# A change to a kernel

A Trainium2 kernel in raw Bass. Each change is traced through the code before it is run; then its result is given, and at the end why.

## The inputs

From the reference program:

~~~python
kernel_name = 'mk_audio_tower_d1_tok_audfeat512_r4_bc9121'
~~~

The reference program's inputs, by name, type and shape:

~~~text
x: float32 [64, 375, 8]
L0_tok_W: float32 [128, 128]
L0_tok_b: float32 [128]
L0_attn_gamma: float32 [128]
L0_attn_beta: float32 [128]
L0_attn_w_qkv: float32 [128, 384]
L0_attn_res_kernel: float32 [8, 1, 33, 1]
L0_attn_w_out: float32 [128, 128]
L0_attn_b_out: float32 [128]
L0_ffn_gate_w: float32 [128, 8]
L0_ffn_gate_b: float32 [8]
L0_ffn_w1: float32 [8, 128, 256]
L0_ffn_b1: float32 [8, 256]
L0_ffn_w2: float32 [8, 256, 128]
L0_ffn_b2: float32 [8, 128]
~~~

## The kernel

This version passes the check below. Parts that the changes do not touch are left out, as marked.

~~~python
import concourse.bass as bass
from concourse import mybir
from contextlib import ExitStack
F32 = mybir.dt.float32
U32 = mybir.dt.uint32
ALU = mybir.AluOpType
ACT = mybir.ActivationFunctionType
AX = mybir.AxisListType
RMAX = bass.bass_isa.ReduceOp.max
B, L, C = 64, 375, 8
PATCH, STRIDE = 16, 8
D = PATCH * C
NP = (L - PATCH) // STRIDE + 1
HEADS, DH = 8, 16
M = D // 2
PAD = -NP % M
KER = 33
ITERS = 6
EXPERTS, HID = 8, 256
EPS = 1e-5
NS = NP + 1
HALF = 64
BB = 8
UN = BB // 2
BLOCKS = B // BB
TT = 120
TILES = BB * NP // TT
TN = NP // TILES
BT = TILES * TT
BTP = BT + 8
GR = 4
SL = 2 * UN
# ... lines 33 to 42 left out
NG = 4
SLOTS = GR * SL
POINTS = 2 * ITERS
LEAD, TRAIL = (0, 1), (2, 3)
STEPS = BLOCKS * EXPERTS
IDLE = ITERS
BEGIN = ITERS
TAIL = BLOCKS * ITERS
LOOPED = TAIL - BEGIN
CN_ME, CN_MO, CN_ROW, CN_COL, CN_EPS, CN_EPS2, CN_IOTA, CN_W = 128, 129, 130, 131, 132, 133, 134, 144
def wait(eng, sem, value):
    if isinstance(value, int) and value <= 0:
        return
    eng.wait_ge(sem, value)
def wait_apart(eng, met, *waits):
    waits = [(s, v if isinstance(v, int) else eng.to_reg(v)) for s, v in waits]
    eng.wait_ge(*met)
    for s, v in waits:
        wait(eng, s, v)
class Steps:
    def __init__(self, eng, sem, per, met):
        self.eng, self.sem, self.per, self.met, self.base, self.k = eng, sem, per, met, 0, 0
    def start(self, block):
        self.base, self.k = block * self.per, 0
    def done(self, ins, apart=False):
        ins.then_inc(self.sem, 1)
        self.k += 1
        if apart:
            wait_apart(self.eng, self.met, (self.sem, self.base + self.k))
        else:
            self.eng.wait_ge(self.sem, self.base + self.k)
    def end(self):
        assert self.k == self.per, self.k
def tower(nc, x, tok_w, tok_b, gamma, beta, w_qkv, res_k, w_out, b_out, gate_w, gate_b, w1, b1, w2, b2,
          consts, scratch, out):
    ctx = ExitStack()
    with ctx:
        def sb(name, shape, dt=F32):
            return ctx.enter_context(nc.sbuf_tensor(name, shape, dt))
        def sem(name):
            return ctx.enter_context(nc.semaphore(name))
        bank = [ctx.enter_context(nc.psum_tensor(f"bank{i}", [128, 512], F32)) for i in range(8)]
        cn = sb("cn", [128, CN_W])
        ident = cn[:, 0:128]
# ... lines 87 to 94 left out
        kpad = sb("kpad", [HEADS, 2 * NP + 1])
        band = sb("band", [128, HEADS, NS])
        bands = sb("bands", [128, HEADS, NS])
        gw_sb = sb("gw_sb", [D, EXPERTS])
        gb_sb = sb("gb_sb", [128, EXPERTS])
        w1_sb = sb("w1_sb", [D, EXPERTS, HID])
        w2_sb = sb("w2_sb", [128, 2 * EXPERTS, D])
        b1_rows = sb("b1_rows", [2 * EXPERTS, 128])
        b1_sb = sb("b1_sb", [128, 2 * EXPERTS])
        b2_sb = sb("b2_sb", [EXPERTS, D])
        resid = sb("resid", [TT, BLOCKS * TILES, D])
# ... lines 106 to 110 left out
        patT = sb("patT", [D, BTP])
# ... lines 112 to 121 left out
        normT = sb("normT", [D, BB, HALF])
        qeo = sb("qeo", [D, BB, 2, NS])
        kT = sb("kT", [D, BB, NS])
        E = [sb(f"E{i}", [128, SL, NS]) for i in range(2)]
        X = [sb(f"X{i}", [128, SL, HALF]) for i in range(2)]
# ... lines 127 to 139 left out
            return [whole[:, CUT[g]:CUT[g + 1], :] for g in range(NG)]
        P, Q, W, T, PF = part("P"), part("Q"), part("W"), part("T"), part("PF")
        gv = sb("gv", [128, SLOTS, DH])
        bv = sb("bv", [128, UN, D])
        O = sb("O", [128, UN, D])
# ... lines 145 to 151 stand in the diff
        topi = sb("topi", [TT, TILES, 8], U32)
        topf = sb("topf", [TT, TILES, 8])
        oh1 = sb("oh1", [TT, TILES, EXPERTS])
        oh2 = sb("oh2", [TT, TILES, EXPERTS])
        dl = sb("dl", [TT, TILES, EXPERTS])
        ex = sb("ex", [TT, TILES, EXPERTS])
# ... lines 158 to 167 stand in the diff
        s_init, s_psum = sem("s_init"), sem("s_psum")
        s_pat, s_pt, s_patT, s_h, s_h0 = sem("s_pat"), sem("s_pt"), sem("s_patT"), sem("s_h"), sem("s_h0")
        s_mv, s_var, s_rstd, s_x1, s_res = sem("s_mv"), sem("s_var"), sem("s_rstd"), sem("s_x1"), sem("s_res")
        s_nm, s_nt, s_normT = sem("s_nm"), sem("s_nt"), sem("s_normT")
        s_q, s_k, s_v, s_qk, s_vals, s_vx = sem("s_q"), sem("s_k"), sem("s_v"), sem("s_qk"), sem("s_vals"), sem("s_vx")
        s_s, s_sub, s_ex, s_norm, s_x = sem("s_s"), sem("s_sub"), sem("s_ex"), sem("s_norm"), sem("s_x")
        s_mx, s_turner = sem("s_mx"), sem("s_turner")
        s_xt, s_xte, s_g, s_gram, s_cs = sem("s_xt"), sem("s_xte"), sem("s_g"), sem("s_gram"), sem("s_cs")
        s_d1, s_d2, s_hb = sem("s_d1"), sem("s_d2"), sem("s_hb")
        s_den, s_den2, s_lamc, s_dd, s_dmax, s_es = (sem("s_den"), sem("s_den2"), sem("s_lamc"), sem("s_dd"),
                                                      sem("s_dmax"), sem("s_es"))
        s_p0 = [sem(f"s_p0{g}") for g in range(NG)]
        s_p = [sem(f"s_p{g}") for g in range(NG)]
        s_pp = [sem(f"s_pp{g}") for g in range(NG)]
        s_w = [sem(f"s_w{g}") for g in range(NG)]
        s_qs = [sem(f"s_qs{g}") for g in range(NG)]
# ... lines 184 to 189 stand in the diff
        s_mv2, s_var2, s_rstd2, s_xn, s_xnt, s_xnT = (sem("s_mv2"), sem("s_var2"), sem("s_rstd2"), sem("s_xn"),
                                                     sem("s_xnt"), sem("s_xnT"))
        s_gt, s_dl, s_exg, s_wt, s_wtt, s_wT, s_b2, s_acc = (sem("s_gt"), sem("s_dl"), sem("s_exg"), sem("s_wt"),
                                                            sem("s_wtt"), sem("s_wT"), sem("s_b2"), sem("s_acc"))
# ... lines 194 to 200 stand in the diff
        def over_blocks(eng, body):
            body(0)
            with eng.Fori(1, BLOCKS - 1) as blk:
                body(blk)
            body(BLOCKS - 1)
        def turned_of(blk):
            return blk - 1 if 0 <= blk - 1 < BLOCKS else None
        def expert_step(i):
# ... lines 209 to 214 stand in the diff
            return (t // POINTS, t % POINTS // 2, t % 2) if 0 <= t < BLOCKS * POINTS else None
        def rows3(ap, blk, n):
            return ap[:, bass.ds(blk * n, n), :]
        @block.sync
        def _(sp):
            def load_patches(blk):
                wait(sp, s_pt, blk)
                for t in range(TILES):
                    src = bass.AP(tensor=x.tensor, offset=blk * (BB * L * C) + t * (TN * STRIDE * C),
                                  ap=[[L * C, BB], [STRIDE * C, TN], [1, D]])
                    sp.dma_start(pat[:, t, :], src).then_inc(s_pat, 16)
            load_patches(0)
            sp.dma_start(kraw[:, :], res_k.rearrange("h a k b -> h (a k b)")).then_inc(s_kraw, 16)
            load_patches(1)
            sp.wait_ge(s_kpad, 2)
            sp.dma_start(scratch[:, :], kpad[:, :]).then_inc(s_scr, 16)
            sp.wait_ge(s_scr, 16)
            for lo, _ in halves:
                src = bass.AP(tensor=scratch.tensor, offset=0, ap=[[1, NS], [2 * NP + 1, HEADS], [1, NS]])
# ... lines 234 to 266 stand in the diff
            def roots(blk):
                wait_apart(pool, (s_cn, 16), (s_mv, blk + 1), (s_nm, blk))
                pool.tensor_scalar(sd[:, 0, :], mv[:, :, 1], EPS, None, ALU.add).then_inc(s_var, 1)
                pool.tensor_scalar(sd[:, 1, :], mv[:, :, 1], 1.0 + EPS, EPS * EPS, ALU.mult, ALU.add).then_inc(s_var, 1)
                pool.wait_ge(s_var, 2 * blk + 2)
                pool.tensor_tensor(out=rstd[:, :, :], in0=sd[:, :, :], in1=half[:, :, :], op=ALU.pow).then_inc(s_rstd, 1)
            def residual(blk):
                wait_apart(pool, (s_cn, 16), (s_h0, blk + 1), (s_rstd, blk + 1))
                for t in range(TILES):
                    ins = pool.tensor_scalar(x1[:, t, :], h0[:, t, :], mv[:, t, 0:1], rstd[:, 0, t:t + 1],
                                             ALU.subtract, ALU.mult)
                ins.then_inc(s_x1, 1)
                pool.tensor_tensor(out=h0b[:, :, :], in0=h0[:, :, :],
                                   in1=bout_sb[0:TT, :].unsqueeze(1).broadcast_to([TT, TILES, D]),
                                   op=ALU.add).then_inc(s_hb, 1)
                pool.wait_ge(s_hb, blk + 1)
                pool.wait_ge(s_x1, blk + 1)
                pool.tensor_tensor(out=rows3(resid, blk, TILES), in0=h0b[:, :, :], in1=x1[:, :, :],
                                   op=ALU.add).then_inc(s_res, 1)
            def values(blk, g):
                i = blk * GR + g
                pool.wait_ge(s_vals, blk + 1)
                wait(pool, s_g, 2 * i - 2)
                src = vals[:, bass.ds(blk * UN, UN), 2 * DH * g:2 * DH * (g + 1)]
                pool.tensor_copy(XT[g % 2][:, :, 0:DH].rearrange("p (u a) d -> p u a d", a=2),
                                 src.rearrange("p u (a d) -> p u a d", a=2)).then_inc(s_vx, 1)
            def scale_rows(blk, g):
                i = blk * GR + g
                pool.wait_ge(s_norm, i + 1)
                wait(pool, s_xt, i - 1)
                pool.tensor_tensor(out=X[g % 2][:, :, 0:NS], in0=E[g % 2][:, :, :],
                                   in1=ri[g % 2][:, :].unsqueeze(2).broadcast_to([128, SL, NS]),
                                   op=ALU.mult).then_inc(s_x, 1)
                pool.tensor_tensor(out=rowsum[:, bass.ds(i * SL, SL)], in0=rs[g % 2][:, :],
                                   in1=ri[g % 2][:, :], op=ALU.mult).then_inc(s_d2, 1)
            def columns(i, b):
                pool.wait_ge(s_xte, i + 1)
                pool.tensor_copy(colsum[:, bass.ds(i * SL, SL)], XT[b][:, :, NY]).then_inc(s_cs, 1)
            pool.wait_ge(s_init, N_INIT)
# ... lines 306 to 310 left out
            pool.dma_start(gb_sb[:, :], gate_b.partition_broadcast(128)).then_inc(s_wc, 16)
            pool.dma_start(w1_sb[:, :, :], w1.rearrange("e h f -> h e f")).then_inc(s_wc, 16)
            pool.dma_start(w2_sb[:, :, :], w2.rearrange("e (c f) h -> f (e c) h", c=2)).then_inc(s_wc, 16)
            pool.dma_start(b1_rows[:, :], b1.rearrange("e (c f) -> (e c) f", c=2)).then_inc(s_wc, 16)
            pool.dma_start(b2_sb[:, :], b2).then_inc(s_wc, 16)
# ... lines 316 to 333 left out
            def next_p(blk, g):
                lo, hi = blk * SLOTS + CUT[g], blk * SLOTS + CUT[g + 1]
                pool.tensor_tensor(out=P[g], in0=gram[:, lo:hi, DH:NY],
                                   in1=lamc[:, 0:1].unsqueeze(2).broadcast_to([128, hi - lo, NS]),
                                   op=ALU.mult).then_inc(s_p0[g], 1)
            def linear_term(blk, k, g):
                n = blk * ITERS + k
                pool.wait_ge(s_qs[g], n + 1)
                pool.wait_ge(s_w[g], n + 1)
                wait(pool, s_p[g], n)
                pool.tensor_tensor(out=T[g], in0=Q[g], in1=W[g], op=ALU.add).then_inc(s_t[g], 1)
            def root2(blk):
                pool.wait_ge(s_mv2, blk + 1)
                wait(pool, s_xn, blk)
                pool.tensor_scalar(sd2, mv2[:, :, 1], EPS, None, ALU.add).then_inc(s_var2, 1)
# ... lines 349 to 351 left out
            for blk in range(BLOCKS + 2):
                for j in range(POINTS):
# ... lines 354 to 357 left out
                    for g in range(NG):
                        step = step_of(blk, j, g)
                        if step and step[1:] == (ITERS - 1, 0) and step[0] + 1 < BLOCKS:
                            next_p(step[0] + 1, g)
                    if j == 4 and turned_of(blk) is not None:
                        root2(turned_of(blk))
        @block.scalar
        def _(act):
            act.dma_start(cn[:, :], consts).then_inc(s_cn, 16)
            act.dma_start(tokw_sb[:, :], tok_w).then_inc(s_wa, 16)
            act.dma_start(tokb_sb[:, :], tok_b.partition_broadcast(128)).then_inc(s_wa, 16)
# ... lines 369 to 371 left out
            act.dma_start(bout_sb[:, :], b_out.partition_broadcast(128)).then_inc(s_wa, 16)
            act.dma_start(wout_sb[:, :], w_out).then_inc(s_wb, 16)
            def patches(blk):
                act.wait_ge(s_pt, blk + 1)
                wait(act, s_h, blk)
                act.activation(patT[:, 0:BT], bank[0][:, 0:BT], ACT.Copy).then_inc(s_patT, 1)
            def normed(blk):
                act.wait_ge(s_nt, blk + 1)
                wait(act, s_v, blk)
                act.activation(normT[:, :, 1:NS].rearrange("p b (t n) -> p b t n", t=TILES),
                               bank[0][:, 0:BT].rearrange("p (t b n) -> p b t n", t=TILES, b=BB),
                               ACT.Identity, bias=bet_sb[:, 0:1], scale=gam_sb[:, 0:1]).then_inc(s_normT, 1)
            def queries_keys(blk):
                q = bank[2][:, 0:BW].rearrange("p (b n) -> p b n", b=BB)
                act.wait_ge(s_q, blk + 1)
                act.activation(qeo[:, :, 0, :], q, ACT.Copy, scale=cn[:, CN_ME:CN_ME + 1]).then_inc(s_qk, 1)
                act.activation(qeo[:, :, 1, :], q, ACT.Copy, scale=cn[:, CN_MO:CN_MO + 1]).then_inc(s_qk, 1)
                act.wait_ge(s_k, blk + 1)
                act.activation(kT[:, :, :], bank[3][:, 0:BW].rearrange("p (b n) -> p b n", b=BB),
                               ACT.Copy).then_inc(s_qk, 1)
            def values(blk):
                act.wait_ge(s_v, blk + 1)
                act.activation(rows3(vals, blk, UN), bank[0][:, :].rearrange("p (u d) -> p u d", u=UN),
                               ACT.Copy).then_inc(s_vals, 1)
            def exps(i, b):
                act.wait_ge(s_sub, i + 1)
                act.activation(E[b][:, :, :], E[b][:, :, :], ACT.Exp).then_inc(s_ex, 1)
            turned = bank[6][:, 0:SL * NZ].rearrange("p (s n) -> p s n", s=SL)
            def xt_out(i, b):
                act.wait_ge(s_xt, i + 1)
                wait(act, s_cs, i - 1)
                wait(act, s_g, 2 * i - 2)
                act.activation(XT[b][:, :, DH:NY + 1], turned, ACT.Copy,
                               scale=cn[:, CN_ROW:CN_ROW + 1]).then_inc(s_xte, 1)
            def gram_out(i):
                act.wait_ge(s_g, 2 * i + 2)
                to = rows3(gram, i, SL).rearrange("p (s a) n -> p s a n", a=2)
                act.activation(to[:, :, 0, :], bank[7][:, 0:SL // 2 * NY].rearrange("p (s n) -> p s n", n=NY),
                               ACT.Copy).then_inc(s_gram, 1)
                for here, there in swaps:
                    act.activation(to[here, :, 1, :], bank[1][there, 0:SL // 2 * NY].rearrange("p (s n) -> p s n", n=NY),
                                   ACT.Copy).then_inc(s_gram, 1)
            act.wait_ge(s_cn, 16)
            act.wait_ge(s_wa, 16 * N_WA)
            act.wait_ge(s_init, N_FIRST)
# ... lines 417 to 442 left out
            body(BLOCKS - 2, ahead=False)
            body(BLOCKS - 1, more=False, ahead=False)
            last = BLOCKS * GR - 1
            gram_out(last - 1)
            xt_out(last, last % 2)
# ... lines 448 to 454 stand in the diff
                    act.activation(P[g], gram[:, CUT[g]:CUT[g + 1], DH:NY], ACT.Copy,
                                   scale=lamc[:, 0:1]).then_inc(s_p0[g], 1)
            def scaled(blk, k, g):
                n = blk * ITERS + k
                if k == 0:
                    act.wait_ge(s_p0[g], blk + 1)
                else:
                    act.wait_ge(s_p[g], n)
                wait(act, s_t[g], n)
                for to, fro in swaps:
                    ins = act.activation(Q[g][to, :, :], P[g][fro, :, :], ACT.Copy, scale=T_IN)
# ... lines 466 to 473 stand in the diff
                act.activation(xnF[:, 0:BT], bank[4][:, 0:BT], ACT.Copy).then_inc(s_xnF, 1)
            def values_out(blk):
                wait(act, s_r, 2 * blk)
                act.activation(gv[:, :, :], gram[:, blk * SLOTS:(blk + 1) * SLOTS, 0:DH], ACT.Copy).then_inc(s_gv, 1)
                act.activation(bv[:, :, :], vals[:, blk * UN:(blk + 1) * UN, :], ACT.Copy).then_inc(s_gv, 1)
            def gate_exp(blk):
                act.wait_ge(s_dl, blk + 1)
                act.activation(ex[:, :, :], dl[:, :, :], ACT.Exp).then_inc(s_exg, 1)
            def attention_rows(blk):
                act.wait_ge(s_ot, blk + 1)
                act.activation(OT[:, 0:BT].rearrange("p (t b n) -> p b t n", t=TILES, b=BB),
# ... lines 485 to 500 stand in the diff
            for g in LEAD:
                scaled(0, 0, g)
            for blk in range(PASSES):
                c = turned_of(blk)
                for j in range(POINTS):
                    if c is not None and j == 6 and blk < BLOCKS:
                        xn_here(c)
                    for n, g in enumerate((0, 2, 1, 3)):
# ... lines 509 to 517 stand in the diff
                        elif j == 6:
                            if blk == BLOCKS:
                                xn_here(c)
                            xn_out(c)
                        elif j == 8:
# ... lines 523 to 530 stand in the diff
                dve.memset(bk[:, :], 0.0).then_inc(s_psum, 1)
            dve.memset(kpad[:, :], 0.0).then_inc(s_kpad, 1)
            dve.wait_ge(s_kraw, 16)
            dve.wait_ge(s_kpad, 1)
            first = NP - KER // 2
            dve.tensor_copy(kpad[:, first:first + KER], kraw[:, :]).then_inc(s_kpad, 1)
# ... lines 537 to 541 left out
            for a, (lo, hi) in enumerate(halves):
                weight = cn[lo:hi, CN_ROW:CN_ROW + 1]
                dve.tensor_scalar(turner[lo:hi, a * NZ:a * NZ + NS], ident[lo:hi, lo:hi], weight, None,
                                  ALU.mult).then_inc(s_turner, 1)
                dve.tensor_tensor(out=turner[lo:hi, a * NZ + NS:a * NZ + NZ], in0=weight, in1=weight,
                                  op=ALU.mult).then_inc(s_turner, 1)
# ... lines 548 to 555 left out
            def ln_apply(dst, src, m, r):
                for t in range(TILES):
                    ins = dve.tensor_scalar(dst[:, t, :], src(t), m[:, t, 0:1], r[:, t:t + 1],
                                            ALU.subtract, ALU.mult)
                return ins
            def embed(blk):
                a1.start(blk)
                dve.wait_ge(s_h, blk + 1)
                wait(dve, s_res, blk)
                dve.tensor_tensor(out=h0[:, :, :],
                                  in0=bank[2][0:TT, 0:TILES * D].rearrange("p (t d) -> p t d", t=TILES),
                                  in1=tokb_sb[0:TT, :].unsqueeze(1).broadcast_to([TT, TILES, D]),
                                  op=ALU.add).then_inc(s_h0, 1)
                dve.wait_ge(s_h0, blk + 1)
                ln_stats(lambda t: h0[:, t, :], stats, mv, a1).then_inc(s_mv, 1)
            def norms(blk):
                dve.wait_ge(s_rstd, blk + 1)
                wait(dve, s_nt, blk)
                ln_apply(nm, lambda t: h0[:, t, :], mv, rstd[:, 1, :]).then_inc(s_nm, 1)
                a1.end()
            def subtract(i, b):
                S = bank[4 + b][:, 0:BW].rearrange("p (s n) -> p s n", s=SL)
                dve.wait_ge(s_s, i + 1)
                dve.reduce_max(mx[b][:, :], S, AX.X).then_inc(s_mx, 1)
                dve.wait_ge(s_mx, i + 1)
                wait(dve, s_x, i - 1)
                dve.tensor_tensor(out=E[b][:, :, :], in0=S,
                                  in1=mx[b][:, :].unsqueeze(2).broadcast_to([128, SL, NS]),
                                  op=ALU.subtract).then_inc(s_sub, 1)
            def normalise(i, b):
                e = E[b]
                a2.start(i)
                dve.wait_ge(s_ex, i + 1)
                wait(dve, s_d2, i - 1)
                a2.done(dve.reduce_sum(r0[:, :], e[:, :, :], AX.X))
                a2.done(dve.scalar_tensor_tensor(out=rs[b][:, :], in0=e[:, :, 0], scalar=float(PAD - 1),
                                                 in1=r0[:, :], op0=ALU.mult, op1=ALU.add))
# ... lines 593 to 612 left out
            dve.reduce_max(cmax[:, :], colsum[:, :], AX.X).then_inc(s_dmax, 1)
            dve.wait_ge(s_d2, BLOCKS * GR)
            dve.reduce_max(den[:, 1:2], rowsum[:, :], AX.X).then_inc(s_den, 1)
            dve.wait_ge(s_dmax, 1)
            dve.tensor_scalar(den[:, 0:1], cmax[:, :], cn[:, CN_COL:CN_COL + 1], None, ALU.mult).then_inc(s_den, 1)
            dve.wait_ge(s_den2, 1)
            dve.tensor_tensor(out=dprod[:, :], in0=den2[:, 0:1], in1=den2[:, 1:2], op=ALU.mult).then_inc(s_dmax, 1)
            dve.wait_ge(s_dmax, 2)
            dve.reciprocal(drec[:, :], dprod[:, :]).then_inc(s_dmax, 1)
# ... lines 622 to 627 stand in the diff
            def squared(g):
                return bank[g][:, 0:(CUT[g + 1] - CUT[g]) * NS].rearrange("p (s n) -> p s n", n=NS)
            def first_half(blk, k, g):
                n = blk * ITERS + k
                dve.wait_ge(s_qs[g], n + 1)
                dve.wait_ge(s_pp[g], n + 1)
                dve.scalar_tensor_tensor(out=W[g], in0=Q[g], scalar=W_IN, in1=squared(g),
                                         op0=ALU.mult, op1=ALU.subtract).then_inc(s_w[g], 1)
            def second_half(blk, k, g):
                n = blk * ITERS + k
                dve.wait_ge(s_t[g], n + 1)
                dve.wait_ge(s_ww[g], n + 1)
                if k == ITERS - 1:
                    wait(dve, s_r, 2 * blk - (g in LEAD))
                dve.scalar_tensor_tensor(out=(P if k < ITERS - 1 else PF)[g], in0=T[g], scalar=T_OUT, in1=squared(g),
                                         op0=ALU.mult, op1=ALU.subtract).then_inc(s_p[g], 1)
            def h1(blk):
                dve.wait_ge(s_pr, blk + 1)
                r = resid[:, blk * TILES:(blk + 1) * TILES, :]
                dve.tensor_tensor(out=r, in0=bank[4][0:TT, 0:TILES * D].rearrange("p (t d) -> p t d", t=TILES),
                                  in1=r, op=ALU.add).then_inc(s_h1, 1)
            c1 = Steps(dve, s_d3, 1, (s_cn, 16))
            c2 = Steps(dve, s_d4, 8, (s_cn, 16))
            def third_stats(blk):
                c1.start(blk)
                r = resid[:, blk * TILES:(blk + 1) * TILES, :]
                dve.wait_ge(s_h1, blk + 1)
                ln_stats(lambda t: r[:, t, :], stats2, mv2, c1).then_inc(s_mv2, 1)
            def third_norm(blk):
                r = resid[:, blk * TILES:(blk + 1) * TILES, :]
                dve.wait_ge(s_rstd2, blk + 1)
                wait(dve, s_xnt, blk)
                ln_apply(xn, lambda t: r[:, t, :], mv2, rstd2).then_inc(s_xn, 1)
                c1.end()
            def every(ap, n):
                return ap.unsqueeze(2).broadcast_to([TT, TILES, n])
            def gate(blk):
                c2.start(blk)
                dve.wait_ge(s_gt, blk + 1)
                c2.done(dve.tensor_tensor(
                    out=lg[:, :, :], in0=bank[4][0:TT, 0:TILES * EXPERTS].rearrange("p (t e) -> p t e", t=TILES),
                    in1=gb_sb[0:TT, :].unsqueeze(1).broadcast_to([TT, TILES, EXPERTS]), op=ALU.add), True)
# ... lines 670 to 672 left out
                dve.tensor_tensor(out=dl[:, :, :], in0=lg[:, :, :], in1=every(top[:, :, 0], EXPERTS),
# ... lines 674 to 677 left out
            def gate_rest(blk):
                c2.done(dve.tensor_copy(topf[:, :, :], topi[:, :, :]))
                places = cn[0:TT, CN_IOTA:CN_IOTA + EXPERTS].unsqueeze(1).broadcast_to([TT, TILES, EXPERTS])
                dve.tensor_tensor(out=oh1[:, :, :], in0=places, in1=every(topf[:, :, 0], EXPERTS), op=ALU.is_equal)
                c2.done(dve.tensor_tensor(out=oh2[:, :, :], in0=places, in1=every(topf[:, :, 1], EXPERTS),
                                          op=ALU.is_equal))
                c2.done(dve.tensor_tensor(out=oh1[:, :, :], in0=oh1[:, :, :], in1=oh2[:, :, :], op=ALU.add))
                dve.wait_ge(s_exg, blk + 1)
                c2.done(dve.tensor_tensor(out=em[:, :, :], in0=ex[:, :, :], in1=oh1[:, :, :], op=ALU.mult))
                dve.reduce_sum(es[:, :], em[:, :, :], AX.X).then_inc(s_es, 1)
                dve.wait_ge(s_es, blk + 1)
# ... lines 689 to 696 stand in the diff
            def attention_out(blk):
                dve.wait_ge(s_r, 2 * blk + 2)
                dve.tensor_scalar(O[:, :, :].rearrange("p u (g x) -> p g u x", g=GR),
                                  bank[4][:, :].rearrange("p (g u x) -> p g u x", g=GR, u=UN),
                                  1.0 / RHO, None, ALU.mult).then_inc(s_o, 1)
            def add_bias(blk):
                dve.wait_ge(s_b2, blk + 1)
                r = resid[:, blk * TILES:(blk + 1) * TILES, :]
# ... lines 705 to 730 stand in the diff
                    for g in (0, 2, 1, 3):
                        step = step_of(blk, j, g)
                        if step:
# ... lines 734 to 740 stand in the diff
                        elif j == 3:
                            h1(c)
                            third_stats(c)
                        elif j == 5:
                            third_norm(c)
                        elif j == 8:
                            gate(c)
                        elif j == 9:
                            gate_rest(c)
# ... lines 750 to 755 stand in the diff
                return pe.matmul(out, lhsT, rhs, start=start, stop=stop, skip_group_check=True)
            met = (s_cn, 16)
            pe.wait_ge(s_psum, 8)
            pe.wait_ge(s_init, N_FIRST)
            pe.wait_ge(s_cn, 16)
            def patches(blk):
                pe.wait_ge(s_pat, 16 * TILES * blk + 16 * TILES)
                wait(pe, s_vals, blk)
                for t in range(TILES):
                    ins = pe.transpose(bank[0][:, t * TT:(t + 1) * TT], pat[:, t, :], ident[0:TT, 0:TT])
                ins.then_inc(s_pt, 1)
            def embed(blk):
                pe.wait_ge(s_patT, blk + 1)
                wait(pe, s_h0, blk)
                for t in range(TILES):
                    ins = mm(bank[2][:, t * D:(t + 1) * D], patT[:, t * TT:t * TT + 128], tokw_sb[:, :])
                ins.then_inc(s_h, 1)
            def normed(blk):
                pe.wait_ge(s_nm, blk + 1)
                for t in range(TILES):
                    ins = pe.transpose(bank[0][:, t * TT:(t + 1) * TT], nm[:, t, :], ident[0:TT, 0:TT])
                ins.then_inc(s_nt, 1)
            def qkv(blk):
                pe.wait_ge(s_normT, blk + 1)
                rhs = normT[:, :, 0:NS]
                mm(bank[2][:, 0:BW].rearrange("p (b n) -> p b n", b=BB), wqkv_sb[:, 0:D], rhs).then_inc(s_q, 1)
                mm(bank[3][:, 0:BW].rearrange("p (b n) -> p b n", b=BB), wqkv_sb[:, D:2 * D], rhs).then_inc(s_k, 1)
                for u in range(UN):
                    ins = mm(bank[0][:, u * D:(u + 1) * D], normT[:, 2 * u:2 * u + 2, :].rearrange("p b n -> p (b n)"),
                             wqkv_sb[:, 2 * D:3 * D])
                ins.then_inc(s_v, 1)
            def scores(blk, g):
# ... lines 788 to 790 left out
                wait(pe, s_sub, i - 1)
                r = slice(32 * g, 32 * g + 32)
                for b in range(BB):
# ... lines 794 to 797 left out
            def turn(i, b):
                pe.wait_ge(s_x, i + 1)
                wait(pe, s_xte, i)
                for u in range(UN):
                    ins = mm(bank[6][:, 2 * u * NZ:2 * (u + 1) * NZ],
                             X[b][:, 2 * u:2 * u + 2, :].rearrange("p b n -> p (b n)"), turner[:, :])
                ins.then_inc(s_xt, 1)
            def pair(out_bank, c, lhsT, rhs, **flags):
                n = rhs.shape[-1]
                for lo, hi in halves:
                    ins = mm(out_bank[lo:hi, c:c + n], lhsT[lo:hi, :], rhs[lo:hi, :], **flags)
                return ins
            def products(i, b):
                wait_apart(pe, met, (s_xte, i + 1), (s_vx, i + 1), (s_gram, 3 * i))
                for s in range(SL):
                    c = slice(s // 2 * NY, s // 2 * NY + NY)
                    for a, (lo, hi) in enumerate(halves):
                        to = halves[1 - a] if s % 2 else halves[a]
                        ins = mm((bank[1] if s % 2 else bank[7])[to[0]:to[1], c], XT[b][lo:hi, s, DH:NY],
# ... lines 817 to 819 left out
            def keep_warm():
                for _ in range(WARM_A):
                    mm(bank[3][:, 0:3 * D], ident, wqkv_sb[:, :])
# ... lines 823 to 856 left out
            last = BLOCKS * GR - 1
            turn(last, last % 2)
            products(last, last % 2)
            pe.wait_ge(s_wc, 16 * N_WC)
            pe.wait_ge(s_wb, 16)
# ... lines 862 to 867 stand in the diff
                    c = slice(s * NS, (s + 1) * NS)
                    for g, t, crossed in first + second:
                        for a, (lo, hi) in enumerate(halves):
                            to = halves[1 - a if crossed else a]
                            last[g] = mm(bank[g][to[0]:to[1], c], t[g][lo:hi, s, :], t[g][lo:hi, s, :])
# ... lines 873 to 876 left out
            def p_ready(i, blk, g):
                wait_apart(pe, met, (s_p[g], i), (s_p0[g], blk + 1))
            def w_ready(n, g):
                wait_apart(pe, met, (s_w[g], n))
# ... lines 881 to 892 left out
            def turn_out(blk):
                wait_apart(pe, met, (s_o, blk + 1))
                for u in range(UN):
                    ins = pe.transpose(bank[4][:, u * 128:(u + 1) * 128], O[:, u, :], ident)
                ins.then_inc(s_ot, 1)
            def project(blk):
                wait_apart(pe, met, (s_OT, blk + 1))
                for t in range(TILES):
                    ins = mm(bank[4][:, t * D:(t + 1) * D], OT[:, t * TT:t * TT + 128], wout_sb[:, :])
                ins.then_inc(s_pr, 1)
            def third_norm(blk):
                wait_apart(pe, met, (s_xn, blk + 1))
                for t in range(TILES):
                    ins = pe.transpose(bank[4][:, t * TT:(t + 1) * TT], xn[:, t, :], ident[0:TT, 0:TT])
                ins.then_inc(s_xnt, 1)
            def gate(blk):
                wait_apart(pe, met, (s_xnF, blk + 1))
                for t in range(TILES):
                    ins = mm(bank[4][:, t * EXPERTS:(t + 1) * EXPERTS], xnF[:, t * TT:t * TT + 128], gw_sb[:, :])
# ... lines 912 to 918 stand in the diff
                        j = g * SL + s
                        pair(bank[4], j * DH, PF[g][:, s, :], gv[:, j, :], start=(j == 0), stop=False)
                    for lo, hi in halves:
                        for a in range(2):
                            h = 2 * g + a
                            dst = bank[4][lo:hi, g * SL * DH:(g + 1) * SL * DH].rearrange("p (u a n) -> p u a n", u=UN, a=2)
                            ins = mm(dst[:, :, a, :], bands[lo:hi, h, :],
# ... lines 926 to 928 left out
            pe.wait_ge(s_init, N_INIT)
            pe.wait_ge(s_vals, BLOCKS)
            pe.wait_ge(s_qk, 3 * BLOCKS)
            pe.wait_ge(s_gram, 3 * BLOCKS * GR)
            def up(q, d, w, *ready):
                wait_apart(pe, met, (s_xnT, d + 1), *ready)
# ... lines 935 to 941 stand in the diff
                d, e = real(q)
                up(q, d + 1, w1_sb[:, e, :])
            def weights(blk):
                wait_apart(pe, met, (s_wtF, blk + 1))
                for t in range(TILES):
                    ins = pe.transpose(bank[4][0:EXPERTS, t * TT:(t + 1) * TT], wtF[:, t, :], ident[0:TT, 0:TT])
                ins.then_inc(s_wtt, 1)
            def second_bias(blk):
                wait_apart(pe, met, (s_wT, blk + 1))
                for t in range(TILES):
                    ins = mm(bank[4][:, t * D:(t + 1) * D], wT[:, t * TT:t * TT + 128], b2_sb[:, :])
# ... lines 953 to 962 stand in the diff
            def down_there(q):
                e = real(q)[1]
                down(q + 1, (q - LOOPED + 1) % 2 if q >= LOOPED else 0, w2_sb[:, 2 * e:2 * e + 2, :])
            def warm():
                for _ in range(WARM_C):
                    mm(bank[5][:, :], ident, w1_sb[:, 0:2, :].rearrange("p e f -> p (e f)"))
# ... lines 969 to 987 left out
            with pe.Fori(1, ITERS) as k:
# ... lines 989 to 992 left out
            with pe.Fori(1, BLOCKS) as blk:
                i = blk * ITERS
# ... lines 995 to 1000 left out
                with pe.Fori(1, ITERS) as k:
                    i = blk * ITERS + k
                    even(i, blk)
                    down_here(i - BEGIN)
                    chosen(blk - 1, k, 0)
# ... lines 1006 to 1011 stand in the diff
                if expert_step(i) is not None:
                    up_there(expert_step(i))
                if c is not None:
                    pieces(c, k, 0)
# ... lines 1016 to 1021 stand in the diff
def shape_constants():
    import numpy as np
    cn = np.zeros((128, CN_W), np.float32)
    cn[:, 0:128] = np.eye(128)
    p = np.arange(128)
# ... lines 1027 to 1032 left out
    cn[:, CN_IOTA:CN_IOTA + EXPERTS] = np.arange(EXPERTS)
    return cn
def kernel(**inputs):
# ... lines 1036 to 1040 left out
    for name in _INS:
        a = _np.ascontiguousarray(inputs[name])
        arrays[f"in_{name}"] = a
        args.append(nc.dram_tensor(f"in_{name}", a.shape, F32, kind="ExternalInput").ap())
    arrays["in_consts"] = shape_constants()
    consts = nc.dram_tensor("in_consts", (128, CN_W), F32, kind="ExternalInput").ap()
    scratch = nc.dram_tensor("scratch", (HEADS, 2 * NP + 1), F32, kind="Internal").ap()
    out = nc.dram_tensor("out", (B, NP, D), F32, kind="ExternalOutput").ap()
# ... lines 1049 to 1051 left out
~~~

## The check

Each version is built for the chip and then run in the instruction-level simulator with its race detector on. The run must end, and the outputs must be finite and agree with the reference within bounds. A version can fail by a data race, a semaphore race, a deadlock, NaN or inf, wrong values, a read of memory that it has not written, or a refusal by the build. The simulator fills memory that was never written with NaN and refuses most reads of bytes that still belong to an earlier tile. The race detector takes semaphore waits and drains, with what follows from them, as order. Queue order serves between TensorE's matmuls and transposes, except in the row-tile case below; on another engine it does not order a compute instruction's write after an earlier compute instruction's read, whatever the distance. It also counts as data races, when nothing orders them, two engines on one PSUM bank and 32-partition quadrant, reads included; two matmuls from different row tiles of one tiling mode into one bank and quadrant; and two Pool instructions in which different Q7 cores both read or both write the same 16 partitions, the cores being counted from each operand's start partition. A wait on an engine's compute instruction covers its earlier compute instructions. Most reads of SBUF or PSUM bytes last written under another tensor's name are refused, padding included.

## Change 1, to the kernel above

~~~diff
--- before.py
+++ after.py
@@ -145,7 +145,7 @@
         OT = sb("OT", [D, BTP])
         xn = nm
         stats2, mv2, sd2, rstd2 = stats, mv, sd[:, 0, :], rstd[:, 0, :]
-        xnT, xnF = sb("xnT", [D, BLOCKS * BT]), sb("xnF", [D, BTP])
+        xnT, xnF = sb("xnT", [D, (BLOCKS + 1) * BT]), sb("xnF", [D, BTP])
         w1c, w2c = sb("w1c", [D, HID]), sb("w2c", [128, 2, D])
         lg = sb("lg", [TT, TILES, EXPERTS])
         top = sb("top", [TT, TILES, 8])
@@ -158,10 +158,12 @@
         em = sb("em", [TT, TILES, EXPERTS])
         es = sb("es", [TT, TILES])
         er = sb("er", [TT, TILES])
-        wt, wtF = sb("wt", [TT, BLOCKS * TILES, EXPERTS]), sb("wtF", [TT, TILES, EXPERTS])
+        wtF = sb("wtF", [TT, TILES, EXPERTS])
+        wrow = nc.dram_tensor("wrow", (BLOCKS, EXPERTS, BT), F32, kind="Internal").ap()
+        wB = [t.rearrange("p a b -> p (a b)")[:, 0:BT] for t in (E[0], E[1], X[0])]
+        bz = sb("bz", [128, 2 * EXPERTS, EXPERTS])
         wT = sb("wT", [EXPERTS, BTP])
         hT = sb("hT", [128, 2, 2, BTP])
-        acc = sb("acc", [TT, TILES, D])
         outb = sb("outb", [TT, TILES, D])
         s_cn, s_wa, s_wb, s_wc = sem("s_cn"), sem("s_wa"), sem("s_wb"), sem("s_wc")
         s_kraw, s_kpad, s_scr, s_band, s_bands = sem("s_kraw"), sem("s_kpad"), sem("s_scr"), sem("s_band"), sem("s_bands")
@@ -184,6 +186,8 @@
         s_t = [sem(f"s_t{g}") for g in range(NG)]
         s_ww = [sem(f"s_ww{g}") for g in range(NG)]
         s_r, s_o = sem("s_r"), sem("s_o")
+        s_wd, s_wB, s_bz, s_b2p, s_b2r, s_yT, s_fin = (sem("s_wd"), sem("s_wB"), sem("s_bz"), sem("s_b2p"), sem("s_b2r"),
+                                                       sem("s_yT"), sem("s_fin"))
         s_gv, s_xnF, s_wtF, s_wup, s_wdn = sem("s_gv"), sem("s_xnF"), sem("s_wtF"), sem("s_wup"), sem("s_wdn")
         s_ot, s_OT, s_pr, s_h1 = sem("s_ot"), sem("s_OT"), sem("s_pr"), sem("s_h1")
         s_b1t, s_b1 = sem("s_b1t"), sem("s_b1")
@@ -194,7 +198,7 @@
         s_up, s_hT, s_dn, s_mix, s_d3, s_d4, s_out = (sem("s_up"), sem("s_hT"), sem("s_dn"), sem("s_mix"), sem("s_d3"),
                                                sem("s_d4"), sem("s_out"))
         N_WA, N_WC = 6, 6
-        N_FIRST, N_INIT = 4, 10
+        N_FIRST, N_INIT = 4, 11
         halves = [(0, NS), (HALF, HALF + NS)]
         swaps = [(slice(0, HALF), slice(HALF, 128)), (slice(HALF, 128), slice(0, HALF))]
         block = ctx.enter_context(nc.Block())
@@ -209,6 +213,10 @@
             return i - BEGIN if IDLE <= i - BEGIN < IDLE + STEPS else None
         def real(q):
             return (q - IDLE) // EXPERTS, (q - IDLE) % EXPERTS
+        def ends(i):
+            return {54: 0, 56: 1, 58: 2, 60: 3, 62: 4, 64: 5, 72: 6}.get(i)
+        def slot(d):
+            return slice(d * BT, (d + 1) * BT)
         PASSES = (BEGIN + IDLE + STEPS) // ITERS + 1
         def step_of(blk, j, g):
             t = blk * POINTS + j - (g in TRAIL)
@@ -234,33 +242,39 @@
                 sp.dma_start(band[lo:lo + NS, :, :], src).then_inc(s_band, 16)
             with sp.Fori(2, BLOCKS) as blk:
                 load_patches(blk)
-            def store(blk):
-                sp.wait_ge(s_mix, IDLE + 2 + 8 * blk + 8)
-                for t in range(TILES):
-                    dst = bass.AP(tensor=out.tensor, offset=blk * (BB * NP * D) + t * (TN * D),
-                                  ap=[[NP * D, BB], [D, TN], [1, D]])
-                    sp.dma_start(dst, outb[:, t, :]).then_inc(s_out, 16)
             def up_weights(q):
                 wait(sp, s_up, 2 * q)
                 sp.dma_start(w1c[:, :], w1[real(q)[1], :, :]).then_inc(s_wup, 16)
             def down_weights(q):
                 wait(sp, s_dn, q + 1)
                 sp.dma_start(w2c[:, :, :], w2[real(q)[1], :, :].rearrange("(c f) h -> f c h", c=2)).then_inc(s_wdn, 16)
+            def weight_rows(d):
+                sp.wait_ge(s_wT, d + 1)
+                sp.dma_start(wrow[d, :, :], wT[:, 0:BT]).then_inc(s_wd, 16)
+            def row_over(q):
+                d, e = real(q)
+                sp.wait_ge(s_wd, 16 * d + 16)
+                if q - IDLE >= 3:
+                    sp.wait_ge(s_hT, 2 * (q - 3) + 4)
+                sp.dma_start(wB[q % 3], wrow[d, e, :].partition_broadcast(128)).then_inc(s_wB, 16)
             sp.dma_start(w2c[:, :, :], w2[real(-1)[1], :, :].rearrange("(c f) h -> f c h", c=2)).then_inc(s_wdn, 16)
-            for q in range(LOOPED):
-                up_weights(q)
+            for q in range(IDLE + STEPS):
+                if q < LOOPED:
+                    up_weights(q)
                 if q < LOOPED - 1:
                     down_weights(q)
-                if q - IDLE > EXPERTS and real(q)[1] == 1:
-                    store(real(q)[0] - 1)
-            for blk in range(real(LOOPED - 2)[0], BLOCKS):
-                store(blk)
+                if q % ITERS == 0 and 0 < q // ITERS <= BLOCKS:
+                    weight_rows(q // ITERS - 1)
+                if q == IDLE:
+                    row_over(q)
+                if IDLE <= q and q + 1 < IDLE + STEPS:
+                    row_over(q + 1)
             sp.wait_ge(s_out, 16 * TILES * BLOCKS)
         @block.gpsimd
         def _(pool):
             for t in (normT[:, :, :], patT[:, BT:BTP], X[0][:, :, :], X[1][:, :, :]):
                 pool.memset(t, 0.0).then_inc(s_init, 1)
-            for t in (OT[:, BT:BTP], wT[:, BT:BTP], hT[:, 0, :, :], hT[:, 1, :, BT:BTP], xnF[:, BT:BTP]):
+            for t in (OT[:, BT:BTP], wT[:, BT:BTP], hT[:, 0, :, :], hT[:, 1, :, BT:BTP], xnF[:, BT:BTP], bz[:, :, :]):
                 pool.memset(t, 0.0).then_inc(s_init, 1)
             pool.memset(half[:, :, :], -0.5).then_inc(s_init, 1)
             pool.memset(xnT[:, 0:BT], 0.0).then_inc(s_xnT, 1)
@@ -448,7 +462,9 @@
             gram_out(last)
             act.wait_ge(s_init, N_INIT)
             act.wait_ge(s_b1t, 1)
-            act.activation(b1_sb[:, :], bank[6][:, 0:2 * EXPERTS], ACT.Copy).then_inc(s_b1, 1)
+            act.activation(b1_sb[:, :], bank[6][:, 0:2 * EXPERTS], ACT.Copy, scale=-1.0).then_inc(s_b1, 1)
+            for e in range(EXPERTS):
+                act.activation(bz[:, 2 * e:2 * e + 2, e], bank[6][:, 2 * e:2 * e + 2], ACT.Copy).then_inc(s_bz, 1)
             act.wait_ge(s_lamc, 1)
             def first_p():
                 for g in range(NG):
@@ -466,8 +482,7 @@
                 ins.then_inc(s_qs[g], 1)
             def xn_out(blk):
                 act.wait_ge(s_xnF, blk + 1)
-                to = (blk + 1) % BLOCKS
-                act.activation(xnT[:, to * BT:(to + 1) * BT], xnF[:, 0:BT], ACT.Copy).then_inc(s_xnT, 1)
+                act.activation(xnT[:, slot(blk + 1)], xnF[:, 0:BT], ACT.Copy).then_inc(s_xnT, 1)
             def xn_here(blk):
                 act.wait_ge(s_xnt, blk + 1)
                 wait(act, s_gt, blk)
@@ -485,16 +500,15 @@
                                bank[4][:, :].rearrange("p (b n) -> p b n", b=BB)[:, :, 1:NS].rearrange(
                                    "p b (t n) -> p b t n", t=TILES),
                                ACT.Copy).then_inc(s_OT, 1)
-            def relus(q):
-                e = real(q)[1]
-                b = (q - LOOPED + 1) % 2 if q >= LOOPED else 0
-                for f in range(2):
-                    act.wait_ge(s_up, 2 * q + f + 1)
-                    act.wait_ge(s_dn, q if q > LOOPED else q + 1)
-                    act.activation(hT[:, b, f, 0:BT], bank[5 + f][:, 0:BT], ACT.Relu,
-                                   bias=b1_sb[:, 2 * e + f:2 * e + f + 1]).then_inc(s_hT, 1)
+            def store(d):
+                act.wait_ge(s_fin, d + 1)
+                for t in range(TILES):
+                    dst = bass.AP(tensor=out.tensor, offset=d * (BB * NP * D) + t * (TN * D),
+                                  ap=[[NP * D, BB], [D, TN], [1, D]])
+                    act.dma_start(dst, outb[:, t, :]).then_inc(s_out, 16)
             def turned_weights(blk):
                 act.wait_ge(s_wtt, blk + 1)
+                wait(act, s_wd, 16 * blk)
                 act.activation(wT[:, 0:BT], bank[4][0:EXPERTS, 0:BT], ACT.Copy).then_inc(s_wT, 1)
             act.activation(outb[:, 0, 0:1], cn[0:TT, 0:1], ACT.Copy).then_inc(s_hT, 2 * IDLE + 2)
             first_p()
@@ -509,9 +523,6 @@
                         step = step_of(blk, j + 1, g)
                         if step and step[2] == 0:
                             scaled(step[0], step[1], g)
-                        i = blk * ITERS + j // 2
-                        if n == 1 and expert_step(i) is not None and j % 2 == (i < TAIL):
-                            relus(expert_step(i))
                     if c is not None:
                         if j == 2:
                             attention_rows(c)
@@ -523,8 +534,11 @@
                             gate_exp(c)
                         elif j == 10:
                             turned_weights(c)
+                    if j % 2 and ends(blk * ITERS + j // 2) is not None:
+                        store(ends(blk * ITERS + j // 2))
                     if blk < BLOCKS and j == 9:
                         values_out(blk)
+            store(BLOCKS - 1)
         @block.vector
         def _(dve):
             for bk in bank:
@@ -622,6 +636,8 @@
             dve.wait_ge(s_dmax, 3)
             dve.tensor_scalar(lamc[:, :], drec[:, :], RHO, None, ALU.mult).then_inc(s_lamc, 1)
             dve.memset(top[:, :, :], 0.0).then_inc(s_mix, IDLE + 2)
+            dve.wait_ge(s_b2p, 1)
+            dve.tensor_tensor(out=b2_sb[:, :], in0=bank[4][0:EXPERTS, 0:D], in1=b2_sb[:, :], op=ALU.add).then_inc(s_b2r, 1)
             dve.wait_ge(s_band, 16 * 2)
             for lo, hi in halves:
                 dve.tensor_scalar(bands[lo:hi, :, :], band[lo:hi, :, ::-1], RHO, None, ALU.mult).then_inc(s_bands, 1)
@@ -689,8 +705,6 @@
                 c2.done(dve.reciprocal(er[:, :], es[:, :]))
                 c2.end()
             def gate_weights(blk):
-                dve.tensor_tensor(out=wt[:, blk * TILES:(blk + 1) * TILES, :], in0=em[:, :, :],
-                                  in1=every(er[:, :], EXPERTS), op=ALU.mult).then_inc(s_wt, 1)
                 wait(dve, s_wtt, blk)
                 dve.tensor_tensor(out=wtF[:, :, :], in0=em[:, :, :], in1=every(er[:, :], EXPERTS),
                                   op=ALU.mult).then_inc(s_wtF, 1)
@@ -705,26 +719,32 @@
                 dve.wait_ge(s_h1, blk + 1)
                 dve.tensor_tensor(out=r, in0=bank[4][0:TT, 0:TILES * D].rearrange("p (t d) -> p t d", t=TILES),
                                   in1=r, op=ALU.add).then_inc(s_acc, 1)
-            def mix(q):
-                blk, e = real(q)
+            def weighted(q):
+                e = real(q)[1]
+                b = (q - LOOPED + 1) % 2 if q >= LOOPED else 0
+                dve.wait_ge(s_b1, 1)
+                dve.wait_ge(s_wB, 16 * (q - IDLE) + 16)
+                for f in range(2):
+                    dve.wait_ge(s_up, 2 * q + f + 1)
+                    dve.wait_ge(s_dn, q if q > LOOPED else q + 1)
+                    dve.scalar_tensor_tensor(out=hT[:, b, f, 0:BT], in0=bank[5 + f][:, 0:BT],
+                                             scalar=b1_sb[:, 2 * e + f:2 * e + f + 1], in1=wB[q % 3],
+                                             op0=ALU.max, op1=ALU.mult).then_inc(s_hT, 1)
+            def add_up(q):
+                d, e = real(q)
                 dve.wait_ge(s_dn, q + 2)
-                before = acc
-                if e == 0:
-                    dve.wait_ge(s_wt, blk + 1)
-                    dve.wait_ge(s_acc, blk + 1)
+                y = xnT[:, slot(d)]
+                if e:
                     dve.wait_ge(s_mix, q + 2)
-                    before = resid[:, blk * TILES:(blk + 1) * TILES, :]
+                    dve.tensor_tensor(out=y, in0=bank[7][:, 0:BT], in1=y, op=ALU.add).then_inc(s_mix, 1)
                 else:
-                    dve.wait_ge(s_mix, q + 2)
-                dst = acc
-                if e == EXPERTS - 1:
-                    dst = outb
-                    wait(dve, s_out, 16 * TILES * blk)
-                y = bank[7][0:TT, 0:TILES * D].rearrange("p (t d) -> p t d", t=TILES)
-                for t in range(TILES):
-                    ins = dve.scalar_tensor_tensor(out=dst[:, t, :], in0=y[:, t, :], scalar=wt[:, blk * TILES + t, e:e + 1],
-                                                   in1=before[:, t, :], op0=ALU.mult, op1=ALU.add)
-                ins.then_inc(s_mix, 1)
+                    dve.tensor_copy(y, bank[7][:, 0:BT]).then_inc(s_mix, 1)
+            def finish(d):
+                dve.wait_ge(s_yT, d + 1)
+                wait(dve, s_out, 16 * TILES * d)
+                dve.wait_ge(s_acc, d + 1)
+                dve.tensor_tensor(out=outb[:, :, :], in0=bank[d % 2][0:TT, 0:TILES * D].rearrange("p (t d) -> p t d", t=TILES),
+                                  in1=resid[:, d * TILES:(d + 1) * TILES, :], op=ALU.add).then_inc(s_fin, 1)
             for blk in range(PASSES):
                 c = turned_of(blk)
                 for j in range(POINTS):
@@ -734,7 +754,11 @@
                             (second_half if step[2] else first_half)(step[0], step[1], g)
                     i = blk * ITERS + j // 2
                     if expert_step(i - 1) is not None and j % 2 == (i >= TAIL):
-                        mix(expert_step(i - 1))
+                        add_up(expert_step(i - 1))
+                    if expert_step(i) is not None and j % 2 == (i < TAIL):
+                        weighted(expert_step(i))
+                    if j % 2 and ends(i) is not None:
+                        finish(ends(i))
                     if c is not None:
                         if j == 1:
                             attention_out(c)
@@ -750,6 +774,7 @@
                             gate_weights(c)
                         elif j == 11:
                             add_bias(c)
+            finish(BLOCKS - 1)
         @block.tensor
         def _(pe):
             def mm(out, lhsT, rhs, start=True, stop=True):
@@ -862,6 +887,10 @@
             pe.transpose(bank[6][:, 0:2 * EXPERTS], b1_rows[:, :], ident[0:16, 0:16]).then_inc(s_b1t, 1)
             for _ in range(WARM_B):
                 mm(bank[5][:, :], ident, w1_sb[:, 0:2, :].rearrange("p e f -> p (e f)"))
+            pe.wait_ge(s_bz, EXPERTS)
+            for n in range(2 * EXPERTS):
+                ins = mm(bank[4][0:EXPERTS, 0:D], bz[:, n, :], w2_sb[:, n, :], start=(n == 0), stop=(n == 2 * EXPERTS - 1))
+            ins.then_inc(s_b2p, 1)
             def squares(first, second):
                 last = {}
                 for s in range(SL):
@@ -912,7 +941,7 @@
                 ins.then_inc(s_gt, 1)
             def results(blk, part):
                 if part == 0:
-                    wait_apart(pe, met, (s_acc, blk), (s_gv, 2 * blk + 2))
+                    wait_apart(pe, met, (s_acc, blk), (s_gv, 2 * blk + 2), (s_b2r, 1))
                 for g in (LEAD, TRAIL)[part]:
                     wait_apart(pe, met, (s_p[g], ITERS * blk + ITERS))
                     for s in range(SL):
@@ -935,7 +964,7 @@
                 for f in range(2):
                     wait_apart(pe, met, (s_hT, 2 * q + f + 1))
                     mm(bank[5 + f][:, 0:BT], w[:, f * 128:(f + 1) * 128],
-                       xnT[:, bass.ds(d % BLOCKS * BT, BT)]).then_inc(s_up, 1)
+                       xnT[:, bass.ds(d * BT, BT)]).then_inc(s_up, 1)
             def up_here(q):
                 up(q, (q + EXPERTS - IDLE) >> 3, w1c, (s_wup, 16 * q + 16))
             def up_there(q):
@@ -953,10 +982,8 @@
                 ins.then_inc(s_b2, 1)
             def down(p, b, w, *ready):
                 wait_apart(pe, met, (s_hT, 2 * p + 2), (s_mix, p + 1), *ready)
-                for t in range(TILES):
-                    for f in range(2):
-                        ins = mm(bank[7][:, t * D:(t + 1) * D], hT[:, b, f, t * TT:t * TT + 128],
-                                 w[:, f, :], start=(f == 0), stop=(f == 1))
+                for f in range(2):
+                    ins = mm(bank[7][:, 0:BT], w[:, f, :], hT[:, b, f, 0:BT], start=(f == 0), stop=(f == 1))
                 ins.then_inc(s_dn, 1)
             def down_here(p):
                 down(p, 0, w2c, (s_wdn, 16 * p + 16))
@@ -1006,6 +1033,12 @@
                     odd(i, blk)
                     up_here(i - BEGIN)
                     chosen(blk - 1, k, 1)
+            def turn_back(d):
+                wait_apart(pe, met, (s_mix, IDLE + 2 + 8 * d + 8), (s_p[d % 2], BLOCKS * ITERS))
+                wait(pe, s_fin, d - 1)
+                for t in range(TILES):
+                    ins = pe.transpose(bank[d % 2][0:TT, t * D:(t + 1) * D], xnT[:, d * BT + t * TT:d * BT + (t + 1) * TT], ident)
+                ins.then_inc(s_yT, 1)
             even(BLOCKS * ITERS, BLOCKS, lead=False)
             for i in range(TAIL, BEGIN + IDLE + STEPS + 1):
                 c, k = turned_of(i // ITERS), i % ITERS
@@ -1016,6 +1049,9 @@
                 down_there(expert_step(i - 1))
                 if c is not None:
                     pieces(c, k, 1)
+                if ends(i) is not None:
+                    turn_back(ends(i))
+            turn_back(BLOCKS - 1)
 _INS = ['x', 'L0_tok_W', 'L0_tok_b', 'L0_attn_gamma', 'L0_attn_beta', 'L0_attn_w_qkv', 'L0_attn_res_kernel',
         'L0_attn_w_out', 'L0_attn_b_out', 'L0_ffn_gate_w', 'L0_ffn_gate_b', 'L0_ffn_w1', 'L0_ffn_b1',
         'L0_ffn_w2', 'L0_ffn_b2']
~~~

### Trace

1. Hunks in order:
   - `xnT` grows to nine slots of BT=360 columns.
   - `wt` and `acc` go. DRAM `wrow`, `wB` (views of E[0], E[1], X[0]) and `bz` arrive.
   - New semaphores `s_wd, s_wB, s_bz, s_b2p, s_b2r, s_yT, s_fin`. N_INIT becomes 11.
   - `ends` and `slot` are added.
   - SP: stores leave; `weight_rows` and `row_over` come in.
   - Pool: a memset of `bz`.
   - ACT: `b1_sb` negated, `bz` filled, `relus` removed, `store` added, `turned_weights` waits on `s_wd`.
   - DVE: `b2_sb` updated from bank 4; `mix` becomes `weighted`, `add_up`, `finish`.
   - PE: a `bz` product into bank 4, `down` transposed into bank 7, `turn_back` into banks 0 and 1.

2. Constants: NP=45, NS=46, TILES=3, BLOCKS=8, LOOPED=42, TAIL=48. Real steps are q=6..69 at i=q+6. `N_INIT = 11`: memsets count 4+6+1=11, so it agrees. Per-partition space changes by +1440+512-768-1536 bytes, a net saving.

3. Is the algebra right? relu(u+b)·w = max(u,-b)·w + b·w. `b1_sb` has `scale=-1.0`, and `op0=ALU.max, op1=ALU.mult` gives the first term. `bz[:, 2 * e:2 * e + 2, e]` holds b only in column e, so the 16-step accumulation gives row e = b1[e]·w2[e], added into `b2_sb`. The gate-weighted `second_bias` supplies the rest. The values close.

4. Is the bank 4 setup safe? The last score readers of bank 4 precede `s_sub`, then exp, then `s_x`, which `turn(last)` awaits before PE reaches the product. PE has waited `s_wc`, so `b2_sb` is loaded before `s_b2p`. `results` waits `(s_b2r, 1)` before bank 4 is written again. ACT's `bz` reads of bank 6 precede its later increment of 14 on `s_hT`, which `up(0)` needs.

5. Does moving `s_hT` increments from ACT to DVE create a race? DVE's first increment, in `weighted(6)`, waits `s_up` ≥ 13, and those ups waited `s_hT` ≥ 13, which only ACT's 14 can give. That is ordered. After `weighted(q)` the count is 2q+4; `down(q+1)` asks for exactly that and `up(q+1)` for 2q+3 and 2q+4.

6. Is hT overwritten early? For q ≤ 42 the wait is `s_dn` ≥ q+1, so down(q), which reads step q-1, is finished. For q=43, b=0 was written at q=41 and read by down(42), giving 43. q=44 follows the same way with b=1.

7. Does accumulating in `xnT` clobber inputs? `up` reads slot d+1 for real block d, while `add_up` writes slot d. Slot d was read by block d-1, or by the idle steps for d=0. `add_up` waits `s_dn` ≥ q+2, a later PE instruction than those reads. Slot 8 serves block 7. `s_mix` after `add_up(q)` is q+3, which `down(q+2)` asks for. This closes.

8. Is there a deadlock from `weighted` now sitting on DVE? In the loop PE issues even, down(i-6), chosen, odd, up(i-6); DVE does its halves, `add_up` on even j, then halves and `weighted` on odd j. At i=48, `weighted(42)` needs `s_dn` ≥ 43 from down(42), which needs `s_hT` ≥ 86 (from `weighted(41)`) and `s_mix` ≥ 43 (from `add_up(40)`), both earlier. The body of `chosen` is left out, but its consumers' j positions show no cycle.

9. Is `turn_back` safe? Block 0 is at i=54, after all squares; it waits `s_p[d % 2]` ≥ 48, so bank 0 or 1 is free. Reuse waits `s_fin` ≥ d-1, meaning `finish(d-2)` is done. `s_mix` for d=6 must be 64, reached at i=68 < 72. At passes 9 and later no block task stands after `finish`. In `finish`, `s_out` ≥ 48d covers the prior stores, so outb is safe. The transpose is 128x120 with a 128 identity; legal.

10. `s_wd`: `turned_weights(d)` waits 16d before ACT rewrites `wT`, and `weight_rows(d)` follows it through `s_wT`. Hence no two of these DMAs are in flight, and the count names one DMA.

11. `wB` storage: who last touched E and X? Pool's `scale_rows` reads E before `s_x`, and PE reads X in `turn`; SP's first write follows `s_wT`, ACT, `s_wtt` and PE, so both are ordered. Slot reuse: `row_over(q)` waits `s_hT` ≥ 2(q-3)+4, the end of `weighted(q-3)`, the last reader of `wB[q % 3]`. No overwrite, and the view keeps its tensor's name.

12. Does the count on `s_wB` name one DMA? SP in its trip q=6 passes `down_weights(6)` (`s_dn` ≥ 7) and `weight_rows(0)`, then runs `row_over(6)` and at once `row_over(7)`. For q=7 `if q - IDLE >= 3` is false, and `s_wd` ≥ 16 already holds. Nothing waits on `s_wB` between them. Both DMAs post 16 to the same semaphore, while DVE's `weighted(6)` waits `dve.wait_ge(s_wB, 16 * (q - IDLE) + 16)` = 16.

13. Does the SP queue make that safe? The Trainium skill's DMA page says completion is not FIFO per issuing engine, and that two DMAs in flight on one semaphore let a wait pass before the first has landed. The 16 may come partly from DMA 7, with `wB[0]` still incomplete.

14. Does a middle trip escape? In trip q=20, `down_weights(20)` waits `s_dn` ≥ 21. Down(20) needs `s_hT` ≥ 42, so `weighted(19)` has passed and DMA 19 landed. DMA 20 was issued in trip 19 and DMA 21 is issued now, with no wait for 20's landing. `weighted(20)` waits 16·14+16=240, which increments of 20 and 21 can together meet. In the last trips (q ≥ 41) even the `s_dn` wait is absent, so three rows may be in flight. The final wait at q=69 asks for the full 1024 and is exact.

15. Do the other DMA semaphores share this? `s_wup` and `s_wdn` issue only after the previous load was consumed. `s_out` is awaited in full per block. `s_pat` is awaited after all three. Only `s_wB` runs ahead of its waits.

16. Weighing: arithmetic, PSUM hand-offs, hT parity and slots close. The `s_wB` wait is ambiguous from its first use and at nearly every later step, because overlapping DMAs feed one counter. The detector should name it as a semaphore race before the unordered read of `wB` counts. The remaining chance is that it takes DMAs of one queue as ordered.

Verdict before the run: it fails with a semaphore race (chance of passing: 21 in 100).

### Result

The version failed with a semaphore race.

~~~text
SemaphoreRace: DVE (I-3513) waits for semaphore $182 s_wB >= 16, which can be met by SP (I-119) (incremented it to 16) and also by SP (I-121) (incremented it to 32): on hardware the wait may pass after either.
~~~

## Trying a fix

Steps 12 to 14 found this fault. DVE I-3513 is the wait in `weighted(6)` for `s_wB` >= 16; SP I-119 and I-121 fit the back-to-back loads `row_over(6)` and `row_over(7)`, reaching 16 and 32. Each of the three `wB` slots needs its own count.

~~~diff
--- before.py
+++ after.py
@@ -187,6 +187,7 @@
         s_ww = [sem(f"s_ww{g}") for g in range(NG)]
         s_r, s_o = sem("s_r"), sem("s_o")
-        s_wd, s_wB, s_bz, s_b2p, s_b2r, s_yT, s_fin = (sem("s_wd"), sem("s_wB"), sem("s_bz"), sem("s_b2p"), sem("s_b2r"),
-                                                       sem("s_yT"), sem("s_fin"))
+        s_wB = [sem(f"s_wB{n}") for n in range(3)]
+        s_wd, s_bz, s_b2p, s_b2r, s_yT, s_fin = (sem("s_wd"), sem("s_bz"), sem("s_b2p"), sem("s_b2r"),
+                                                 sem("s_yT"), sem("s_fin"))
         s_gv, s_xnF, s_wtF, s_wup, s_wdn = sem("s_gv"), sem("s_xnF"), sem("s_wtF"), sem("s_wup"), sem("s_wdn")
         s_ot, s_OT, s_pr, s_h1 = sem("s_ot"), sem("s_OT"), sem("s_pr"), sem("s_h1")
@@ -257,5 +258,5 @@
                 if q - IDLE >= 3:
                     sp.wait_ge(s_hT, 2 * (q - 3) + 4)
-                sp.dma_start(wB[q % 3], wrow[d, e, :].partition_broadcast(128)).then_inc(s_wB, 16)
+                sp.dma_start(wB[q % 3], wrow[d, e, :].partition_broadcast(128)).then_inc(s_wB[q % 3], 16)
             sp.dma_start(w2c[:, :, :], w2[real(-1)[1], :, :].rearrange("(c f) h -> f c h", c=2)).then_inc(s_wdn, 16)
             for q in range(IDLE + STEPS):
@@ -724,5 +725,5 @@
                 b = (q - LOOPED + 1) % 2 if q >= LOOPED else 0
                 dve.wait_ge(s_b1, 1)
-                dve.wait_ge(s_wB, 16 * (q - IDLE) + 16)
+                dve.wait_ge(s_wB[q % 3], 16 * ((q - IDLE) // 3) + 16)
                 for f in range(2):
                     dve.wait_ge(s_up, 2 * q + f + 1)
~~~

Load q+3 waits for the end of `weighted(q)`, which has waited for load q, so one slot's semaphore never has two loads in flight. Since IDLE is 6, slot q % 3 has received (q-6)//3+1 loads by step q, as the new target counts. Two more semaphores should fit. A hidden race or a deadlock in the left-out order of PE work remains possible, but the other traced hand-offs close. Chance of passing: 84 in 100.

The patched version passed the check.

The pass confirms for the simulator that three counters, `s_wB[q % 3]`, with the target `16 * ((q - IDLE) // 3) + 16`, remove the ambiguous wait, and that the two added semaphores fit; the patched version was not run on a chip. The patch cures the fault. It gives up no overlap and no part of the change: SP issues the same row loads at the same places. The printed lines show no other place to mend.

## Why change 1 failed

The rule comes from the message and the Trainium skill's DMA page: a wait must not be satisfiable by the increments of a different DMA that is still free to finish first. Before the change the gate weights that scale the experts' results were not loaded by DMA. `mix` read them from `wt` in SBUF, which the vector engine wrote itself and ordered by `s_wt`, so no prefetched row had a count to share.

A chip is exposed too (not run): completion is not FIFO per issuing engine. Early completions of a later DMA can fill the count, so `weighted` may multiply by part of an unfinished `wB` row.

The trace in hindsight. The verdict before the run was right. Steps 12 and 13 decided it, and they hold. The conclusion of step 14 holds too, but its remark that DMA 19 has landed once `weighted(19)` has passed does not follow: `weighted(19)` waits for 224, and the increments of loads 19 and 20 can meet that together, since load 20 is issued without a wait for load 19. Recounted: 240 for q=20, 1024 for q=69, 64 on `s_mix` for d=6, and 86 on `s_hT` for down(42). Step 8 rested partly on `chosen`, whose body is left out. The pass of the patched version settles for the simulator the doubts on deadlock, `turn_back`, the E and X views and the negated bias. The chance left open in step 16, that the detector takes DMAs of one queue as ordered, is refuted by the message for the increments of these two DMAs on `s_wB`.

To carry over. When a DMA stream is prefetched into rotating buffers, check for each wait whether a DMA that it does not count can increment the same semaphore without being ordered after that wait or after the increments that it counts. If one can, order its issue so, or use one semaphore per slot, with the slot's reuse gated by the consumer that awaited the previous load. A wait for the total of all the DMAs that can have been issued on the semaphore by then is not at fault.
